# A change to a kernel

A Trainium2 kernel in raw Bass. Each change is traced through the code before it is run; then its result is given, and at the end why.

## The inputs

The reference program's inputs, by name, type and shape:

~~~text
x: float32 [32, 256, 256]
ctx_1024: float32 [32, 256, 256]
itok_Bx1xSx1_0_63: int32 [32, 1, 256, 1]
L0_attn_Wq: float32 [256, 1024]
L0_attn_Wk: float32 [256, 256]
L0_attn_Wv: float32 [256, 256]
L0_attn_Wo: float32 [1024, 256]
L0_xattn_ln_q_w: float32 [256]
L0_xattn_ln_q_b: float32 [256]
L0_xattn_w_q: float32 [256, 256]
L0_xattn_b_q: float32 [256]
L0_xattn_ln_k_w: float32 [256]
L0_xattn_ln_k_b: float32 [256]
L0_xattn_w_k: float32 [256, 256]
L0_xattn_b_k: float32 [256]
L0_xattn_ln_v_w: float32 [256]
L0_xattn_ln_v_b: float32 [256]
L0_xattn_w_v: float32 [256, 256]
L0_xattn_b_v: float32 [256]
L0_xattn_ln_o_w: float32 [256]
L0_xattn_ln_o_b: float32 [256]
L0_xattn_w_o: float32 [256, 256]
L0_xattn_b_o: float32 [256]
L0_ffn_w_gate: float32 [1024, 256]
L0_ffn_w_up: float32 [1024, 256]
L0_ffn_w_down: float32 [256, 1024]
~~~

## The kernel

This version passes the check below. Parts that the changes do not touch are left out, as marked.

~~~python
from contextlib import ExitStack
import numpy as np
import concourse.bass as bass
from concourse import mybir
ALU = mybir.AluOpType
ACT = mybir.ActivationFunctionType
F32 = mybir.dt.float32
BF16 = mybir.dt.bfloat16
F32R = mybir.dt.float32r
I32 = mybir.dt.int32
AX_X = mybir.AxisListType.X
P = 128
B, L, D = 32, 256, 256
TT = L // P
KT = D // P
H, KV, HD = 16, 4, 64
PAIRS = H // 2
XH, XD = 16, 16
WIN = 64
XT = 4
INNER = 1024
IC = INNER // P
MAGIC = 12582912.0
BIG = 1.0e30
EPS = 1e-5
SLOTS = 4
FACTOR = (1.0, 2.0 ** -1, 2.0 ** -4, 2.0 ** -5)
HEAD_ORDER = [8 * (j // 4) + j % 4 + 4 * c for j in range(PAIRS) for c in range(2)]
HALVES = [XD * h + d for h in range(XH) for d in (*range(0, XD, 2), *range(1, XD, 2))]
COUNT = dict(
# ... lines 31 to 36 left out
    SX_mm=4, sx_neg=32, px_exp=8, TX_mm=8, pTx_ready=8, OX_mm=2, ox_ready=2, BX_mm=2, sx_recip=2, o_ready=2,
    o_st=2, o_mv=2, o_eps=1, o_rstd=1, NO_mm=1, noT_hi=1, noT_ready=1, PO_mm=1, y2_ready=1,
    f_st=2, f_mv=2, f_eps=1, f_neg=1, f_rstd=1, f_bias=1, x2_ready=1,
    quant_x=4, xs_ready=1, xs_tanh=1, xq_shift=1, xq_ready=1, XQ_mm=1, xqT_ready=1, G_mm=4, tanh_ready=4, gate_ready=4, U_mm=4, h_ready=4,
    quant_h=8, hs_ready=2, hq_shift=2, hq_ready=2, HT_mm=2, hqT_ready=2, D_mm=2, y3_ready=2,
    z_st=2, z_mv=2, z_eps=1, z_neg=1, z_rstd=1, z_bias=1, out_ready=1, w_mean=1,
)
BANKS = dict(K=3, V=3, Q=3, kT=4, qT=4, O=4, W=4, T=2, TX=3, G=5, U=6, NX=7, QX=7, QXT=7, KV=7, KXT=7, OX=7, BX=7,
             NO=7, PO=7, XQ=7, HT=7, D=7)
SCORES = (0, 1)
XSCORES = (5, 6)
LAST_BANKS = {("KV", 0): 0, ("KV", 1): 1, ("KXT",): 0, ("NX",): 4, ("QX",): 2, ("QXT",): 4, ("OX", 0): 2, ("OX", 1): 2, ("BX", 0): 0, ("BX", 1): 1,
              ("NO",): 2, ("PO",): 4, ("HT", 0): 7, ("HT", 1): 4, ("D", 0): 2, ("D", 1): 3}
LAST_BANKS.update({("TX", s, e): 3 + e for s in range(4) for e in range(2)})
LAST_BANKS.update({(kind, n): (5, 6, 0, 1)[2 * (n % 2) + (kind == "U")] for kind in "GU" for n in range(4)})
LAST_XSCORES = (0, 1)
RAW = 8
BODY = {
    "sp": [
        (2, 'load_cell'), (3, 'load_vs'), (2, 'load_ctxT'), (3, 'fill_kx'), (2, 'load_xtok'), (2, 'load_ctx'),
        (0, 'load_xT'), (4, 'store'),
    ],
    "pe": [
        (4, 'HT', 1), (1, 'S', 0), (1, 'qT', 1), (3, 'TX', 3, 0), (4, 'D', 1), (3, 'TX', 3, 1), (2, 'T', 15), (1, 'S', 1),
        (3, 'OX', 1), (1, 'Q', 0, 2), (3, 'BX', 0), (2, 'O', 3), (1, 'T', 0), (3, 'BX', 1), (1, 'Q', 1, 2), (3, 'NO'),
# ... lines 62 to 99 left out
HEAD = {
# ... lines 101 to 226 left out
TAIL = {
# ... lines 228 to 232 left out
    "pe": [
        (28, 'HT', 1), (31, 'S', 0), (31, 'qT', 1), (29, 'TX', 3, 0), (28, 'D', 1), (29, 'TX', 3, 1), (30, 'T', 15),
        (31, 'S', 1), (29, 'OX', 1), (31, 'Q', 0, 2), (29, 'BX', 0), (30, 'O', 3), (31, 'T', 0), (29, 'BX', 1),
        (31, 'Q', 1, 2), (29, 'NO'), (31, 'T', 1), (31, 'S', 2), (29, 'PO'), (30, 'W', 1), (30, 'KV', 0), (31, 'qT', 2),
        (31, 'T', 2), (31, 'V'), (30, 'KV', 1), (31, 'T', 3), (31, 'S', 3), (31, 'O', 0), (29, 'XQ'), (31, 'T', 4),
        (30, 'NX'), (31, 'T', 5), (31, 'S', 4), (29, 'G', 0), (29, 'U', 0), (30, 'QX'), (31, 'qT', 3), (29, 'G', 1),
        (29, 'U', 1), (31, 'T', 6), (30, 'KXT'), (29, 'G', 2), (31, 'T', 7), (31, 'S', 5), (29, 'U', 2), (31, 'O', 1),
        (31, 'T', 8), (29, 'G', 3), (29, 'U', 3), (30, 'QXT'), (31, 'T', 9), (31, 'S', 6), (30, 'SX', 0), (31, 'W', 0),
        (31, 'T', 10), (30, 'TX', 0, 0), (30, 'SX', 1), (30, 'TX', 0, 1), (31, 'T', 11), (31, 'S', 7), (30, 'TX', 1, 0),
        (30, 'SX', 2), (31, 'O', 2), (30, 'TX', 1, 1), (29, 'HT', 0), (30, 'SX', 3), (30, 'OX', 0), (30, 'TX', 2, 0),
        (31, 'T', 12), (29, 'D', 0), (30, 'TX', 2, 1), (29, 'HT', 1), (30, 'TX', 3, 0), (29, 'D', 1), (30, 'TX', 3, 1),
        (30, 'OX', 1), (31, 'KV', 0), (31, 'T', 13), (30, 'BX', 0), (31, 'T', 14), (31, 'KV', 1), (30, 'BX', 1),
        (31, 'T', 15), (30, 'NO'), (31, 'O', 3), (30, 'PO'), (31, 'KXT'), (31, 'W', 1), (31, 'fill', 3, 5), (30, 'XQ'),
        (31, 'NX'), (31, 'fill', 3, 6), (30, 'G', 0), (30, 'U', 0), (31, 'QX'), (30, 'G', 1), (31, 'fill', 3, 12),
        (31, 'QXT'), (30, 'U', 1), (31, 'fill', 3, 3), (31, 'SX', 0), (31, 'fill', 2, 12), (31, 'SX', 1), (31, 'TX', 0, 0),
        (31, 'TX', 0, 1), (30, 'G', 2), (30, 'U', 2), (31, 'SX', 2), (31, 'TX', 1, 0), (31, 'TX', 1, 1), (30, 'G', 3),
        (30, 'U', 3), (31, 'SX', 3), (31, 'OX', 0), (31, 'TX', 2, 0), (31, 'TX', 2, 1), (31, 'fill', 7, 4), (31, 'TX', 3, 0),
        (31, 'TX', 3, 1), (31, 'OX', 1), (30, 'HT', 0), (31, 'BX', 0), (31, 'BX', 1), (31, 'fill', 5, 4), (31, 'NO'),
        (30, 'D', 0), (30, 'HT', 1), (31, 'PO'), (30, 'D', 1), (31, 'fill', 5, 42), (31, 'XQ'), (31, 'fill', 3, 2),
        (31, 'G', 0), (31, 'U', 0), (31, 'G', 1), (31, 'U', 1), (31, 'fill', 3, 8), (31, 'G', 2), (31, 'U', 2),
        (31, 'fill', 3, 8), (31, 'G', 3), (31, 'U', 3), (31, 'fill', 3, 16), (31, 'HT', 0), (31, 'fill', 3, 8), (31, 'D', 0),
        (31, 'fill', 3, 8), (31, 'HT', 1), (31, 'fill', 5, 4), (31, 'D', 1),
    ],
    "dve": [
        (29, 'SX', 3), (30, 'CS'), (28, 'D', 0), (30, 'R', 15), (31, 'kT'), (28, 'HT', 1), (31, 'S', 0), (30, 'mask'),
        (28, 'D', 1), (28, 'ZS'), (31, 'qT', 1), (31, 'R', 0), (31, 'R', 1), (31, 'S', 1), (31, 'R', 2), (29, 'BX', 0),
        (31, 'Q', 0, 2), (29, 'BX', 1), (29, 'OS'), (30, 'O', 3), (29, 'NO'), (31, 'S', 2), (31, 'Q', 1, 2), (29, 'PO'),
        (29, 'FS'), (30, 'W', 1), (31, 'R', 3), (31, 'R', 4), (31, 'R', 5), (30, 'KV', 0), (29, 'QN'), (31, 'qT', 2),
        (29, 'QC'), (30, 'KV', 1), (31, 'S', 3), (31, 'R', 6), (29, 'XQ'), (30, 'YS'), (31, 'O', 0), (30, 'NX'),
        (31, 'R', 7), (31, 'S', 4), (29, 'U', 0), (30, 'QX'), (29, 'U', 1), (31, 'qT', 3), (30, 'KXT'), (31, 'R', 8),
        (31, 'R', 9), (29, 'HS', 0), (29, 'U', 2), (31, 'S', 5), (30, 'QXT'), (29, 'U', 3), (31, 'O', 1), (31, 'S', 6),
        (31, 'R', 10), (31, 'R', 11), (31, 'R', 12), (30, 'SX', 0), (31, 'W', 0), (29, 'HS', 1), (30, 'SX', 1), (31, 'S', 7),
        (29, 'HC', 0), (30, 'SX', 2), (29, 'HT', 0), (29, 'HC', 1), (31, 'R', 13), (31, 'R', 14), (31, 'R', 15),
        (30, 'SX', 3), (31, 'CS'), (29, 'D', 0), (29, 'HT', 1), (29, 'D', 1), (29, 'ZS'), (31, 'mask'), (31, 'O', 2),
        (31, 'KV', 0), (30, 'BX', 0), (30, 'BX', 1), (31, 'KV', 1), (30, 'OS'), (30, 'NO'), (31, 'O', 3), (30, 'PO'),
        (30, 'FS'), (31, 'KXT'), (30, 'QN'), (30, 'QC'), (31, 'W', 1), (31, 'YS'), (30, 'XQ'), (31, 'NX'), (30, 'U', 0),
        (31, 'QX'), (31, 'QXT'), (30, 'U', 1), (31, 'SX', 0), (30, 'HS', 0), (31, 'SX', 1), (31, 'TX', 0, 1), (30, 'U', 2),
        (31, 'SX', 2), (31, 'TX', 1, 1), (30, 'U', 3), (31, 'SX', 3), (31, 'TX', 2, 1), (30, 'HC', 0), (30, 'HS', 1),
        (31, 'TX', 3, 1), (30, 'HT', 0), (31, 'BX', 0), (31, 'BX', 1), (31, 'OS'), (30, 'HC', 1), (31, 'NO'), (30, 'D', 0),
        (30, 'HT', 1), (31, 'PO'), (31, 'FS'), (30, 'D', 1), (30, 'ZS'), (31, 'X2'), (31, 'QN'), (31, 'QC'), (31, 'XQ'),
        (31, 'U', 0), (31, 'U', 1), (31, 'HS', 0), (31, 'U', 2), (31, 'U', 3), (31, 'HC', 0), (31, 'HS', 1), (31, 'HT', 0),
        (31, 'HC', 1), (31, 'D', 0), (31, 'HT', 1), (31, 'D', 1), (31, 'ZS'), (31, 'out'),
    ],
    "act": [
        (29, 'TX', 1, 1), (29, 'SX', 2), (29, 'OX', 0), (29, 'TX', 2, 0), (30, 'T', 13), (31, 'kT'), (29, 'TX', 2, 1),
        (29, 'SX', 3), (29, 'TX', 3, 0), (30, 'T', 14), (31, 'qT', 1), (29, 'TX', 3, 1), (31, 'S', 0), (29, 'OX', 1),
        (30, 'T', 15), (31, 'S', 1), (31, 'Q', 0, 2), (30, 'O', 3), (31, 'T', 0), (28, 'out'), (29, 'NO'), (31, 'Q', 1, 2),
        (31, 'T', 1), (31, 'S', 2), (29, 'X2'), (31, 'qT', 2), (31, 'V'), (31, 'T', 2), (31, 'T', 3), (31, 'S', 3),
        (31, 'O', 0), (31, 'T', 4), (30, 'NX'), (29, 'G', 0), (31, 'T', 5), (31, 'S', 4), (29, 'G', 1), (31, 'qT', 3),
        (31, 'T', 6), (31, 'C'), (29, 'G', 2), (31, 'T', 7), (31, 'O', 1), (31, 'T', 8), (29, 'G', 3), (31, 'S', 5),
        (31, 'T', 9), (31, 'S', 6), (30, 'SX', 0), (30, 'TX', 0, 0), (31, 'T', 10), (30, 'TX', 0, 1), (30, 'SX', 1),
        (31, 'T', 11), (30, 'TX', 1, 0), (31, 'S', 7), (30, 'TX', 1, 1), (30, 'SX', 2), (30, 'OX', 0), (30, 'TX', 2, 0),
        (30, 'SX', 3), (30, 'TX', 2, 1), (30, 'TX', 3, 0), (30, 'TX', 3, 1), (31, 'O', 2), (31, 'T', 12), (30, 'OX', 1),
        (31, 'T', 13), (31, 'T', 14), (31, 'T', 15), (30, 'NO'), (31, 'O', 3), (29, 'out'), (30, 'X2'), (31, 'NX'),
        (30, 'G', 0), (30, 'G', 1), (31, 'SX', 0), (31, 'TX', 0, 0), (31, 'SX', 1), (30, 'G', 2), (31, 'TX', 1, 0),
        (31, 'SX', 2), (30, 'G', 3), (31, 'OX', 0), (31, 'TX', 2, 0), (31, 'SX', 3), (31, 'TX', 3, 0), (31, 'OX', 1),
        (31, 'NO'), (30, 'out'), (31, 'G', 0), (31, 'G', 1), (31, 'G', 2), (31, 'G', 3),
    ],
    "pool": [
        (30, 'R', 11), (30, 'R', 12), (28, 'HS', 1), (30, 'R', 13), (30, 'R', 14), (30, 'C'), (30, 'R', 15), (31, 'R', 0),
        (31, 'R', 1), (31, 'R', 2), (28, 'ZS'), (30, 'CS'), (31, 'Q', 0, 2), (29, 'OS'), (31, 'Q', 1, 2), (29, 'FS'),
        (31, 'R', 3), (31, 'R', 4), (31, 'R', 5), (29, 'QN'), (31, 'R', 6), (30, 'YS'), (30, 'KV', 1), (30, 'X1'),
        (31, 'R', 7), (31, 'R', 8), (31, 'R', 9), (30, 'QX'), (31, 'R', 10), (31, 'R', 11), (31, 'C'), (29, 'HS', 0),
        (29, 'HS', 1), (31, 'R', 12), (31, 'R', 13), (31, 'R', 14), (31, 'R', 15), (31, 'CS'), (29, 'ZS'), (30, 'OS'),
        (31, 'KV', 1), (30, 'FS'), (30, 'QN'), (31, 'YS'), (31, 'X1'), (30, 'HS', 0), (30, 'HS', 1), (31, 'OS'), (31, 'FS'),
        (30, 'ZS'), (31, 'HS', 0), (31, 'ZS'),
    ],
}
P_WIDE, P_BIAS, P_CENTRED, P_CROSSED, PRE_DVE = 4, 14, 38, 43, 56
EMPTIED = {
# ... lines 303 to 322 left out
def home(batch, kind, *args):
    return LAST_BANKS.get((kind, *args), BANKS.get(kind)) if batch == B - 1 else BANKS.get(kind)
def xscores(batch):
    return LAST_XSCORES if batch == B - 1 else XSCORES
def holds(batch, kind, args, bank):
    if kind in ("SX", "S"):
        return bank in (xscores(batch) if kind == "SX" else SCORES)
    return bank == (RAW if kind in ("load_xT", "load_ctxT") else home(batch, kind, *args))
FILL = max(x[0] for steps in BODY.values() for x in steps) + 1
def order(engine):
    return HEAD[engine] + [(it - lag, *step) for it in range(FILL, B) for lag, *step in BODY[engine]] + TAIL[engine]
def freed(sem, bank, steps, n):
    for batch, *step in reversed(steps[:n]):
        if holds(batch, step[0], step[1:], bank) or (step == ["prep", 5] and bank == 7):
            if batch == B - 1 and step[0] == "TX":
                _, s, e = step
                return (sem["pTx_last"], s + 1) if e else (sem["pTx_ready"], batch * COUNT["pTx_ready"] + s + 1)
            name, k = EMPTIED[tuple(step)]
            return sem[name], batch * COUNT[name] + k + 1
    return sem["begun"], 1
def build(nc, a, out):
    with ExitStack() as ctx:
        def sb(name, shape, dt=F32):
            return ctx.enter_context(nc.sbuf_tensor(name, shape, dt))
        sem = {name: ctx.enter_context(nc.semaphore(name)) for name in COUNT}
        sem["pTx_last"] = ctx.enter_context(nc.semaphore("pTx_last"))
        sem["begun"] = ctx.enter_context(nc.semaphore("begun"))
        first_loaded = [ctx.enter_context(nc.semaphore(f"first{i}_loaded")) for i in range(3)]
        tables_loaded = [ctx.enter_context(nc.semaphore(f"{n}_loaded")) for n in ("rope", "alibi")]
        gb_loaded = ctx.enter_context(nc.semaphore("gb_loaded"))
        w_split = ctx.enter_context(nc.semaphore("w_split"))
        w_rounded = ctx.enter_context(nc.semaphore("w_rounded"))
        crossed_rounded = ctx.enter_context(nc.semaphore("crossed_rounded"))
        w_sums = ctx.enter_context(nc.semaphore("w_sums"))
        later_loaded = [ctx.enter_context(nc.semaphore(f"{n}_loaded")) for n in ("crossed", "wo", "ternary")]
        pool_consts = ctx.enter_context(nc.semaphore("pool_consts"))
        pre_dve = ctx.enter_context(nc.semaphore("pre_dve"))
        waits_passed = ctx.enter_context(nc.semaphore("waits_passed"))
        pre_pe = ctx.enter_context(nc.semaphore("pre_pe"))
        wo_split = ctx.enter_context(nc.semaphore("wo_split"))
        kx_cleared = ctx.enter_context(nc.semaphore("kx_cleared"))
        psum = [ctx.enter_context(nc.psum_tensor(f"bank{i}", [P, 512], F32)) for i in range(8)]
        def at(name, batch, k=0):
            count = batch * COUNT[name] + k + 1
            return (sem[name], count) if count > 0 else (sem["begun"], 1)
        def landed(name, batch):
            return at(name, batch, COUNT[name] - 1)
        QKV = (2 * KV + H) * HD
# ... lines 371 to 397 left out
        wk1 = sb("wk1", [P, 3])
# ... lines 399 to 413 left out
        qtok = sb("qtok", [P, TT, 8 * HD])
# ... lines 415 to 434 left out
        qx_tok = sb("qx_tok", [P, TT, D])
        kx_tok = sb("kx_tok", [P, TT, D])
        ctxt = kx_tok
        q_sin = sb("q_sin", [P, TT, D])
# ... lines 439 to 455 left out
        ax = sb("ax", [P, 6, TT])
# ... lines 457 to 504 left out
        POOL_CONSTS = 8
        block = ctx.enter_context(nc.Block())
        @block.sync
        def _(sp):
            def one(ap, b):
                return ap[bass.ds(b, 1)]
            def run(steps):
                for place, (b, *step) in enumerate(steps):
# ... lines 513 to 567 left out
                    elif kind == "store":
                        sp.wait_ge(*at("out_ready", b))
                        sp.dma_start(one(out_dram, b).rearrange("a p t d -> (a p) t d"), (x2_last if b == B - 1 else y3[:])).then_inc(sem["stored"], 16)
            run(order("sp"))
            sp.wait_ge(*landed("stored", B - 1))
        @block.tensor
        def _(pe):
            mm = nc.tensor.matmul
            def transposes(bank, blocks):
                for n, src in enumerate(blocks):
                    last = nc.tensor.transpose(bank[:, n * P:(n + 1) * P], src, ident[:])
                return last
            def transposes16(bank, blocks):
                for n, src in enumerate(blocks):
                    last = nc.tensor.transpose(bank[:].bitcast(BF16)[:, n * P:(n + 1) * P], src, ident16[:])
                return last
            def project(n, t, to, cols):
                parts = ((x_hi, w_hi), (x_lo, w_hi), (x_hi, w_lo))
                for i in range(KT * 3):
                    k, (xs, ws) = i // 3, parts[i % 3]
                    last = mm(to, xs[:, k, t * P:(t + 1) * P], ws[:, k, cols], start=i == 0, stop=i == KT * 3 - 1)
                return last
            def by_token(bank, xs, ws):
                parts = ((xs[0], ws[0]), (xs[1], ws[0]), (xs[0], ws[1]))
                for t in range(TT):
                    for i in range(KT * 3):
                        k, (x, w) = i // 3, parts[i % 3]
                        last = mm(bank[:, t * D:(t + 1) * D], x[:, k, t * P:(t + 1) * P], w[:, k, :], start=i == 0, stop=i == KT * 3 - 1)
                return last
# ... lines 597 to 623 left out
            def run(steps):
                for place, (b, *step) in enumerate(steps):
# ... lines 626 to 723 left out
                    elif kind == "QXT":
                        pe.wait_ge(*at("qx_rot", b))
                        pe.wait_ge(*freed(sem, bank, steps, place))
                        transposes(psum[bank], [qx_tok[:, t, k * P:(k + 1) * P] for k in range(KT) for t in range(TT)])\
# ... lines 728 to 742 left out
                    elif kind == "SX":
# ... lines 744 to 755 left out
                        else:
                            pe.sem_inc(waits_passed, 1)
                            for i in range(2):
                                for r in range(2):
# ... lines 760 to 800 left out
                    elif kind == "XQ":
                        pe.wait_ge(*at("xq_ready", b))
                        pe.wait_ge(*freed(sem, bank, steps, place))
                        transposes16(psum[bank], [xq[:, t, k * P:(k + 1) * P] for k in range(KT) for t in range(TT)])\
# ... lines 805 to 840 left out
        def _(dve):
            v = nc.vector
            def prepare(n):
# ... lines 844 to 858 left out
                elif n == 2:
                    for m in range(2):
                        for t in range(TT):
                            rows = qk_bias[:, m, :].rearrange("p (h d) -> p h d", h=XH)
                            dst = tok_bias[m][:, t, :].rearrange("p (h d) -> p h d", h=XH)
                            sines = sin_bias[m][:, t, :].rearrange("p (h d) -> p h d", h=XH)
                            v.tensor_tensor(dst, rows, ropex[:, m, 0, t:t + 1, :].to_broadcast([P, XH, XD]), ALU.mult).then_inc(pre_dve, 1)
                            for i in range(2):
                                v.tensor_tensor(sines[:, :, i * 8:(i + 1) * 8], rows[:, :, (1 - i) * 8:(2 - i) * 8],
                                                ropex[:, m, 1, t:t + 1, i * 8:(i + 1) * 8].to_broadcast([P, XH, 8]), ALU.mult).then_inc(pre_dve, 1)
                elif n == 3:
                    dve.wait_ge(pre_dve, P_BIAS + 12)
# ... lines 871 to 900 left out
            def ternary(m):
                done = P_CROSSED + 4 + 3 * m
                v.tensor_scalar(stage[m], stage[m], wrec[:, m:m + 1], MAGIC, ALU.mult, ALU.add).then_inc(pre_dve, 1)
                dve.wait_ge(pre_dve, done + 1)
                v.tensor_scalar(stage[m], stage[m], MAGIC, 1.0, ALU.subtract, ALU.min).then_inc(pre_dve, 1)
                dve.wait_ge(pre_dve, done + 2)
                v.tensor_scalar((wg16, wu16, wd16)[m][:].rearrange("p k n -> p (k n)"), stage[m], -1.0, None, ALU.max).then_inc(pre_dve, 1)
                dve.wait_ge(pre_dve, done + 3)
            def run(steps):
                for place, (b, *step) in enumerate(steps):
# ... lines 911 to 955 left out
                    elif kind == "S":
                        p, = args
                        dve.wait_ge(*at("S_mm", b, p))
                        dve.sem_inc(waits_passed, 1)
                        for q in range(2):
                            for c in range(2):
# ... lines 962 to 986 left out
                    elif kind == "YS":
# ... lines 988 to 990 left out
                        dve.wait_ge(*at("y_st", b, 1))
                        dve.sem_inc(waits_passed, 1)
                        for t in range(TT):
                            v.bn_aggr(y_mv[:, t, :], y_bn[:, t, :]).then_inc(sem["y_mv"], 1)
                    elif kind == "NX":
                        dve.wait_ge(*at("yT_hi", b))
                        v.tensor_tensor(yT_lo[:], bank[:].rearrange("p (k n) -> p k n", k=KT), yT_hi[:].bitcast(F32), ALU.subtract)\
                            .then_inc(sem["yT_ready"], 1)
                    elif kind == "NO":
                        dve.wait_ge(*at("noT_hi", b))
                        v.tensor_tensor(noT_lo[:], bank[:].rearrange("p (k n) -> p k n", k=KT), noT_hi[:].bitcast(F32), ALU.subtract)\
                            .then_inc(sem["noT_ready"], 1)
                    elif kind == "QX":
                        dve.wait_ge(*at("o_st", b - 1, 1))
                        dve.wait_ge(*at("xq_ready", b - 1))
                        dve.wait_ge(*at("y_rstd", b))
                        dve.wait_ge(*at("QX_mm", b))
                        for t in range(TT):
                            heads = bank[:, t * D:(t + 1) * D].rearrange("p (h n) -> p h n", h=XH)
                            sines = q_sin[:, t, :].rearrange("p (h n) -> p h n", h=XH)
                            scale = y_rstd[:, TT + t:TT + t + 1]
                            v.scalar_tensor_tensor(out=qx_tok[:, t, :].rearrange("p (h n) -> p h n", h=XH), in0=heads, scalar=scale,
                                                   in1=ropex[:, 1, 0, t:t + 1, :].to_broadcast([P, XH, XD]), op0=ALU.mult, op1=ALU.mult)
                            for i in range(2):
                                ins = v.scalar_tensor_tensor(
                                    out=sines[:, :, i * 8:(i + 1) * 8], in0=heads[:, :, (1 - i) * 8:(2 - i) * 8], scalar=scale,
                                    in1=ropex[:, 1, 1, t:t + 1, i * 8:(i + 1) * 8].to_broadcast([P, XH, 8]), op0=ALU.mult, op1=ALU.mult)
                        ins.then_inc(sem["qx_prod"], 1)
                        if b == B - 1:
                            dve.wait_ge(*at("qx_prod", b))
                            v.tensor_tensor(qx_tok[:], qx_tok[:], q_sin[:], ALU.add).then_inc(sem["qx_rot"], 1)
                    elif kind == "QXT":
                        dve.wait_ge(*at("QXT_mm", b))
                        v.tensor_tensor(qx[:], bank[:].rearrange("p (k n) -> p k n", k=KT), turned_bias[:, 1, :, :], ALU.add)\
                            .then_inc(sem["qxT_ready"], 1)
                    elif kind == "CS":
                        dve.wait_ge(*landed("ctx_loaded", b))
                        for t in range(TT):
                            v.bn_stats(c_bn[:, t, :], ctxt[:, t, :]).then_inc(sem["c_st"], 1)
                        dve.wait_ge(*at("c_st", b, 1))
                        dve.sem_inc(waits_passed, 1)
                        for t in range(TT):
                            v.bn_aggr(c_mv[:, t, :], c_bn[:, t, :]).then_inc(sem["c_mv"], 1)
                    elif kind == "KV":
# ... lines 1035 to 1044 left out
                        for i in range(2):
                            ins = v.scalar_tensor_tensor(
                                out=sines[:, :, i * 8:(i + 1) * 8], in0=heads[:, :, (1 - i) * 8:(2 - i) * 8], scalar=scale,
                                in1=ropex[:, 0, 1, t:t + 1, i * 8:(i + 1) * 8].to_broadcast([P, XH, 8]), op0=ALU.mult, op1=ALU.mult)
                        ins.then_inc(sem["kx_prod"], 1)
                        v.scalar_tensor_tensor(out=vx[:, t, :, 0:XD], in0=bank[:, D:2 * D].rearrange("p (h n) -> p h n", h=XH),
                                               scalar=c_rstd[:, t:t + 1], in1=brow[:, 0, :].rearrange("p (h n) -> p h n", h=XH),
# ... lines 1052 to 1065 left out
                    elif kind == "SX":
# ... lines 1067 to 1069 left out
                        dve.wait_ge(*at("SX_mm", b, s))
                        dve.sem_inc(waits_passed, 1)
                        for r in range(2):
                            for h in range(4):
# ... lines 1074 to 1082 left out
                    elif kind == "X2":
                        dve.wait_ge(*at("f_rstd", b))
                        dve.sem_inc(waits_passed, 1)
                        for t in range(TT):
                            ins = v.tensor_scalar(x2_last[:, t, :], y2[:, t, :], f_mv[:, t, 0:1], f_rstd[:, t:t + 1], ALU.subtract, ALU.mult)
                        ins.then_inc(sem["x2_ready"], 1)
                    elif kind == "out":
                        dve.wait_ge(*at("z_rstd", b))
                        dve.sem_inc(waits_passed, 1)
                        for t in range(TT):
                            ins = v.tensor_scalar(x2_last[:, t, :], x2_last[:, t, :], z_mv[:, t, 0:1], z_rstd[:, t:t + 1], ALU.subtract, ALU.mult)
                        ins.then_inc(sem["out_ready"], 1)
                    elif kind == "BX":
                        q, = args
# ... lines 1097 to 1100 left out
                        v.tensor_tensor(o_tok[:, q, :].rearrange("p (h n) -> p h n", h=XH), heads[:, :, 0:XD],
                                        recx[:, q, :].unsqueeze(2).to_broadcast([P, XH, XD]), ALU.mult).then_inc(sem["o_ready"], 1)
                    elif kind == "OS":
                        dve.wait_ge(*at("o_ready", b, 1))
                        for t in range(TT):
                            v.bn_stats(o_bn[:, t, :], o_tok[:, t, :]).then_inc(sem["o_st"], 1)
                        dve.wait_ge(*at("o_st", b, 1))
                        dve.sem_inc(waits_passed, 1)
                        for t in range(TT):
                            v.bn_aggr(o_mv[:, t, :], o_bn[:, t, :]).then_inc(sem["o_mv"], 1)
                    elif kind == "PO":
# ... lines 1112 to 1114 left out
                        for t in range(TT):
                            ins = v.scalar_tensor_tensor(out=y2[:, t, :], in0=bank[:, t * D:(t + 1) * D], scalar=o_rstd[:, t:t + 1],
                                                         in1=x1[:, t, :], op0=ALU.mult, op1=ALU.add)
                        ins.then_inc(sem["y2_ready"], 1)
                    elif kind == "FS":
                        dve.wait_ge(*at("y2_ready", b))
                        for t in range(TT):
                            v.bn_stats(f_bn[:, t, :], y2[:, t, :]).then_inc(sem["f_st"], 1)
                        dve.wait_ge(*at("f_st", b, 1))
                        dve.sem_inc(waits_passed, 1)
                        for t in range(TT):
                            v.bn_aggr(f_mv[:, t, :], f_bn[:, t, :]).then_inc(sem["f_mv"], 1)
                    elif kind == "QN":
                        dve.wait_ge(*at("x2_ready", b))
                        v.tensor_reduce(amx[:], x2_last if b == B - 1 else x2[:], AX_X, ALU.max, apply_absolute_value=True).then_inc(sem["quant_x"], 1)
                        dve.wait_ge(*at("quant_x", b, 0))
                        for t in range(TT):
                            ins = v.tensor_scalar(ax[:, 0, t:t + 1], amx[:, t:t + 1], EPS, None, ALU.max)
                        ins.then_inc(sem["quant_x"], 1)
                        dve.wait_ge(*at("quant_x", b, 1))
                        v.reciprocal(ax[:, 1, :], ax[:, 0, :]).then_inc(sem["quant_x"], 1)
                        for t in range(TT):
                            ins = v.tensor_scalar(ax[:, 3, t:t + 1], ax[:, 0, t:t + 1], 1.0 / 127.0, None, ALU.mult)
                        ins.then_inc(sem["quant_x"], 1)
                        dve.wait_ge(*at("quant_x", b, 2))
                        for t in range(TT):
                            ins = v.tensor_scalar(ax[:, 2, t:t + 1], ax[:, 1, t:t + 1], 127.0, None, ALU.mult)
                        ins.then_inc(sem["xs_ready"], 1)
                        dve.wait_ge(*at("tanh_ready", b - 1, 3))
                        dve.wait_ge(*at("quant_x", b, 3))
                        for t in range(TT):
                            v.tensor_scalar(ax[:, 5, t:t + 1], ax[:, 3, t:t + 1], ax[:, 3, t:t + 1], wk1[:, 1:2], ALU.mult, ALU.mult)
                        for t in range(TT):
                            ins = v.tensor_scalar(ax[:, 4, t:t + 1], ax[:, 3, t:t + 1], wk1[:, 0:1], None, ALU.mult)
                        ins.then_inc(sem["xs_tanh"], 1)
                        if b == B - 1:
                            dve.wait_ge(*at("xs_ready", b))
                            dve.sem_inc(waits_passed, 1)
                            for t in range(TT):
                                ins = v.tensor_scalar(xshift[:, t, :], x2_last[:, t, :], ax[:, 2, t:t + 1], MAGIC, ALU.mult, ALU.add)
                            ins.then_inc(sem["xq_shift"], 1)
                    elif kind == "QC":
                        dve.wait_ge(*at("xq_shift", b))
                        dve.wait_ge(*at("XQ_mm", b - 1))
                        v.tensor_scalar(xq[:], xshift[:], MAGIC, 127.0, ALU.subtract, ALU.min).then_inc(sem["xq_ready"], 1)
                    elif kind == "XQ":
                        dve.wait_ge(*at("XQ_mm", b))
                        v.tensor_scalar(xqT[:], bank[:].bitcast(BF16)[:, 0:KT * L].rearrange("p (k n) -> p k n", k=KT),
                                        -128.0, None, ALU.max).then_inc(sem["xqT_ready"], 1)
                    elif kind == "U":
                        n, = args
                        t, c = n // 2, n % 2
                        part = hh[:, t, c * 512:(c + 1) * 512]
                        dve.wait_ge(*at("tanh_ready", b, n))
                        v.scalar_tensor_tensor(out=part, in0=part, scalar=1.0, in1=psum[home(b, "G", n)][:], op0=ALU.add, op1=ALU.mult)\
# ... lines 1170 to 1173 left out
                    elif kind == "HS":
# ... lines 1175 to 1177 left out
                        dve.wait_ge(*at("quant_h", b, 4 * t))
                        v.tensor_scalar(hs[:, 1, t:t + 1], hs[:, 0, t:t + 1], ax[:, 5, t:t + 1], EPS, ALU.mult, ALU.max).then_inc(sem["quant_h"], 1)
                        dve.wait_ge(*at("quant_h", b, 4 * t + 1))
                        v.reciprocal(hs[:, 2, t:t + 1], hs[:, 1, t:t + 1]).then_inc(sem["quant_h"], 1)
                        v.tensor_scalar(hs[:, 4, t:t + 1], hs[:, 1, t:t + 1], 1.0 / 127.0, wk1[:, 2:3], ALU.mult, ALU.mult).then_inc(sem["quant_h"], 1)
                        dve.wait_ge(*at("quant_h", b, 4 * t + 2))
                        v.tensor_scalar(hs[:, 3, t:t + 1], hs[:, 2, t:t + 1], 127.0, ax[:, 5, t:t + 1], ALU.mult, ALU.mult).then_inc(sem["hs_ready"], 1)
                        if b == B - 1 and t == 1:
                            dve.wait_ge(*at("hs_ready", b, t))
                            v.tensor_scalar(hh[:, t, :], hh[:, t, :], hs[:, 3, t:t + 1], MAGIC, ALU.mult, ALU.add).then_inc(sem["hq_shift"], 1)
                    elif kind == "HC":
                        t, = args
                        dve.wait_ge(*at("hq_shift", b, t))
                        dve.wait_ge(*at("HT_mm", b, t - 1))
                        v.tensor_scalar(hq[:], hh[:, t, :], MAGIC, 127.0, ALU.subtract, ALU.min).then_inc(sem["hq_ready"], 1)
                    elif kind == "HT":
                        t, = args
# ... lines 1195 to 1203 left out
                    elif kind == "ZS":
                        dve.wait_ge(*at("y3_ready", b, 1))
                        for t in range(TT):
                            v.bn_stats(z_bn[:, t, :], (x2_last if b == B - 1 else y3)[:, t, :]).then_inc(sem["z_st"], 1)
                        dve.wait_ge(*at("z_st", b, 1))
                        dve.sem_inc(waits_passed, 1)
                        for t in range(TT):
                            v.bn_aggr(z_mv[:, t, :], z_bn[:, t, :]).then_inc(sem["z_mv"], 1)
# ... lines 1212 to 1214 left out
        def _(act):
            def run(steps):
                for place, (b, *step) in enumerate(steps):
# ... lines 1218 to 1255 left out
                    elif kind == "X2":
                        act.wait_ge(*landed("stored", b - 1))
                        act.wait_ge(*at("f_bias", b))
                        for t in range(TT):
                            ins = nc.scalar.activation(x2[:, t, :], y2[:, t, :], ACT.Identity, bias=f_bias[:, t:t + 1], scale=f_rstd[:, t:t + 1])
                        ins.then_inc(sem["x2_ready"], 1)
                    elif kind == "out":
                        act.wait_ge(*at("z_bias", b))
                        for t in range(TT):
                            ins = nc.scalar.activation(y3[:, t, :], y3[:, t, :], ACT.Identity, bias=z_bias[:, t:t + 1], scale=z_rstd[:, t:t + 1])
                        ins.then_inc(sem["out_ready"], 1)
                    elif kind == "Q":
                        t, c = args
                        n = 2 * c + t - 1
                        act.wait_ge(*at("proj_mm", b, n))
                        nc.scalar.copy(qtok[:, t, :], bank[:]).then_inc(sem["q_raw"], 1)
                    elif kind == "V":
                        act.wait_ge(*at("O_mm", b - 1, 3))
# ... lines 1274 to 1309 left out
                    elif kind == "SX":
                        s, = args
                        for i in range(8):
# ... lines 1313 to 1315 left out
                            if i % 4 == 3:
                                ins.then_inc(sem["px_exp"], 1)
                    elif kind == "TX":
                        s, e = args
# ... lines 1320 to 1335 left out
                            .then_inc(sem["tanh_ready"], 1)
# ... lines 1337 to 1340 left out
        def _(pool):
            g = nc.gpsimd
            def run(steps):
                for place, (b, *step) in enumerate(steps):
# ... lines 1345 to 1364 left out
                    elif kind == "Q":
# ... lines 1366 to 1371 left out
                        pool.wait_ge(*at("rot_prod", b, n + 1))
                        g.tensor_tensor(qtok[:, t, :], qtok[:, t, :], by_sin[:], ALU.add).then_inc(sem["rot_sum"], 1)
                    elif kind == "R":
                        n, = args
# ... lines 1376 to 1379 left out
                    elif kind == "YS":
                        pool.wait_ge(*at("y_mv", b, 1))
                        pool.sem_inc(waits_passed, 1)
                        g.tensor_scalar(y_var[:, 0:TT], y_mv[:, :, 1], EPS, None, ALU.add).then_inc(sem["y_eps"], 1)
                        g.tensor_scalar(y_var[:, TT:2 * TT], y_mv[:, :, 1], 1.0 + EPS, EPS * EPS, ALU.mult, ALU.add).then_inc(sem["y_eps"], 1)
# ... lines 1385 to 1387 left out
                    elif kind == "X1":
                        pool.wait_ge(*at("x2_ready", b - 1))
                        pool.wait_ge(*at("y_rstd", b))
                        pool.sem_inc(waits_passed, 1)
                        for t in range(TT):
                            ins = g.tensor_scalar(x1[:, t, :], y[:, t, :], y_negm[:, t:t + 1], y_rstd[:, t:t + 1], ALU.add, ALU.mult)
                        ins.then_inc(sem["x1_norm"], 1)
                        pool.wait_ge(*at("x1_norm", b))
                        g.tensor_tensor(x1[:], x1[:], brow[:, 1:2, :].to_broadcast([P, TT, D]), ALU.add).then_inc(sem["x1_ready"], 1)
                    elif kind == "QX":
                        pool.wait_ge(*at("qx_prod", b))
                        g.tensor_tensor(qx_tok[:], qx_tok[:], q_sin[:], ALU.add).then_inc(sem["qx_rot"], 1)
                    elif kind == "KV" and args[0] == 1:
                        pool.wait_ge(*at("kx_prod", b, 1))
                        g.tensor_tensor(kx_tok[:], kx_tok[:], k_sin[:], ALU.add).then_inc(sem["kx_rot"], 1)
                    elif kind == "CS":
                        pool.wait_ge(*at("c_mv", b, 1))
                        pool.sem_inc(waits_passed, 1)
                        g.tensor_scalar(c_var[:, 0:TT], c_mv[:, :, 1], EPS, None, ALU.add).then_inc(sem["c_eps"], 1)
                        pool.wait_ge(*at("c_eps", b))
                        g.tensor_tensor(c_rstd[:, 0:TT], c_var[:, 0:TT], minus_half[:, 0:TT], ALU.pow).then_inc(sem["c_rstd"], 1)
                    elif kind == "OS":
                        pool.wait_ge(*at("o_mv", b, 1))
                        pool.sem_inc(waits_passed, 1)
                        g.tensor_scalar(o_var[:, 0:TT], o_mv[:, :, 1], EPS, None, ALU.add).then_inc(sem["o_eps"], 1)
                        pool.wait_ge(*at("o_eps", b))
                        g.tensor_tensor(o_rstd[:, 0:TT], o_var[:, 0:TT], minus_half[:, 0:TT], ALU.pow).then_inc(sem["o_rstd"], 1)
                    elif kind == "FS":
                        pool.wait_ge(*at("f_mv", b, 1))
                        pool.sem_inc(waits_passed, 1)
                        g.tensor_scalar(f_var[:, 0:TT], f_mv[:, :, 1], EPS, None, ALU.add).then_inc(sem["f_eps"], 1)
                        if b < B - 1:
# ... lines 1420 to 1426 left out
                    elif kind == "QN":
                        pool.wait_ge(*at("xq_ready", b - 1))
                        pool.wait_ge(*at("xs_ready", b))
                        pool.sem_inc(waits_passed, 1)
                        for t in range(TT):
                            ins = g.tensor_scalar(xshift[:, t, :], x2[:, t, :], ax[:, 2, t:t + 1], MAGIC, ALU.mult, ALU.add)
                        ins.then_inc(sem["xq_shift"], 1)
                    elif kind == "HS":
                        t, = args
                        pool.wait_ge(*at("hs_ready", b, t))
                        pool.sem_inc(waits_passed, 1)
                        g.tensor_scalar(hh[:, t, :], hh[:, t, :], hs[:, 3, t:t + 1], MAGIC, ALU.mult, ALU.add).then_inc(sem["hq_shift"], 1)
                    elif kind == "ZS":
                        pool.wait_ge(*at("z_mv", b, 1))
                        pool.sem_inc(waits_passed, 1)
                        g.tensor_scalar(z_var[:, 0:TT], z_mv[:, :, 1], EPS, None, ALU.add).then_inc(sem["z_eps"], 1)
                        if b < B - 1:
# ... lines 1444 to 1462 left out
def rope_table(n, dim, first):
    inv = (np.float32(1.0) / np.power(np.float32(10000.0), np.arange(0, dim, 2, dtype=np.float32) / np.float32(dim))).astype(np.float32)
    freqs = (np.arange(first, first + n, dtype=np.float32)[:, None] * inv[None, :]).astype(np.float32)
    emb = np.concatenate([freqs, freqs], axis=-1).astype(np.float64)
    return np.cos(emb), np.sin(emb)
def by_tile(table):
    return table.reshape(TT, P, -1).transpose(1, 0, 2).reshape(P, -1)
def constants():
    f = lambda x: np.ascontiguousarray(x, dtype=np.float32)
    cos, sin = rope_table(L, HD, 0)
# ... lines 1473 to 1484 left out
def kernel(**inputs):
# ... lines 1486 to 1504 left out
    aps = {k: nc.dram_tensor(f"in_{k}", v.shape, mybir.dt.from_np(v.dtype), kind="ExternalInput").ap() for k, v in arrays.items()}
    out = nc.dram_tensor("out_y", (B * L, D), F32, kind="ExternalOutput").ap()
# ... lines 1507 to 1510 left out
~~~

## The check

Each version is built for the chip and then run in the instruction-level simulator with its race detector on. The run must end, and the outputs must be finite and agree with the reference within bounds. A version can fail by a data race, a semaphore race, a deadlock, NaN or inf, wrong values, a read of memory that it has not written, or a refusal by the build. The simulator fills memory that was never written with NaN and refuses most reads of bytes that still belong to an earlier tile. The race detector takes semaphore waits and drains, with what follows from them, as order. Queue order serves between TensorE's matmuls and transposes, except in the row-tile case below; on another engine it does not order a compute instruction's write after an earlier compute instruction's read, whatever the distance. It also counts as data races, when nothing orders them, two engines on one PSUM bank and 32-partition quadrant, reads included; two matmuls from different row tiles of one tiling mode into one bank and quadrant; and two Pool instructions in which different Q7 cores both read or both write the same 16 partitions, the cores being counted from each operand's start partition. A wait on an engine's compute instruction covers its earlier compute instructions. Most reads of SBUF or PSUM bytes last written under another tensor's name are refused, padding included.

## Change 1, to the kernel above

~~~diff
--- before.py
+++ after.py
@@ -242,16 +242,17 @@
         (30, 'SX', 2), (31, 'O', 2), (30, 'TX', 1, 1), (29, 'HT', 0), (30, 'SX', 3), (30, 'OX', 0), (30, 'TX', 2, 0),
         (31, 'T', 12), (29, 'D', 0), (30, 'TX', 2, 1), (29, 'HT', 1), (30, 'TX', 3, 0), (29, 'D', 1), (30, 'TX', 3, 1),
         (30, 'OX', 1), (31, 'KV', 0), (31, 'T', 13), (30, 'BX', 0), (31, 'T', 14), (31, 'KV', 1), (30, 'BX', 1),
-        (31, 'T', 15), (30, 'NO'), (31, 'O', 3), (30, 'PO'), (31, 'KXT'), (31, 'W', 1), (31, 'fill', 3, 5), (30, 'XQ'),
-        (31, 'NX'), (31, 'fill', 3, 6), (30, 'G', 0), (30, 'U', 0), (31, 'QX'), (30, 'G', 1), (31, 'fill', 3, 12),
-        (31, 'QXT'), (30, 'U', 1), (31, 'fill', 3, 3), (31, 'SX', 0), (31, 'fill', 2, 12), (31, 'SX', 1), (31, 'TX', 0, 0),
-        (31, 'TX', 0, 1), (30, 'G', 2), (30, 'U', 2), (31, 'SX', 2), (31, 'TX', 1, 0), (31, 'TX', 1, 1), (30, 'G', 3),
-        (30, 'U', 3), (31, 'SX', 3), (31, 'OX', 0), (31, 'TX', 2, 0), (31, 'TX', 2, 1), (31, 'fill', 7, 4), (31, 'TX', 3, 0),
-        (31, 'TX', 3, 1), (31, 'OX', 1), (30, 'HT', 0), (31, 'BX', 0), (31, 'BX', 1), (31, 'fill', 5, 4), (31, 'NO'),
-        (30, 'D', 0), (30, 'HT', 1), (31, 'PO'), (30, 'D', 1), (31, 'fill', 5, 42), (31, 'XQ'), (31, 'fill', 3, 2),
-        (31, 'G', 0), (31, 'U', 0), (31, 'G', 1), (31, 'U', 1), (31, 'fill', 3, 8), (31, 'G', 2), (31, 'U', 2),
-        (31, 'fill', 3, 8), (31, 'G', 3), (31, 'U', 3), (31, 'fill', 3, 16), (31, 'HT', 0), (31, 'fill', 3, 8), (31, 'D', 0),
-        (31, 'fill', 3, 8), (31, 'HT', 1), (31, 'fill', 5, 4), (31, 'D', 1),
+        (31, 'T', 15), (30, 'NO'), (31, 'O', 3), (30, 'PO'), (31, 'KXT'), (31, 'W', 1), (31, 'fill', 3, 3), (31, 'NX'),
+        (31, 'fill', 3, 10), (31, 'QX'), (31, 'fill', 3, 14), (30, 'XQ'), (31, 'QXT'), (30, 'G', 0), (30, 'U', 0),
+        (31, 'SX', 0), (30, 'G', 1), (30, 'U', 1), (31, 'fill', 2, 6), (31, 'SX', 1), (31, 'TX', 0, 0), (31, 'TX', 0, 1),
+        (30, 'G', 2), (30, 'U', 2), (31, 'SX', 2), (31, 'TX', 1, 0), (31, 'TX', 1, 1), (30, 'G', 3), (30, 'U', 3),
+        (31, 'fill', 7, 4), (31, 'SX', 3), (31, 'OX', 0), (31, 'TX', 2, 0), (31, 'TX', 2, 1), (31, 'fill', 7, 8),
+        (31, 'TX', 3, 0), (31, 'TX', 3, 1), (31, 'fill', 7, 8), (31, 'OX', 1), (30, 'HT', 0), (31, 'BX', 0), (31, 'BX', 1),
+        (31, 'fill', 5, 8), (31, 'NO'), (30, 'D', 0), (31, 'PO'), (30, 'HT', 1), (31, 'fill', 5, 36), (30, 'D', 1),
+        (31, 'fill', 5, 12), (31, 'XQ'), (31, 'fill', 3, 2), (31, 'G', 0), (31, 'U', 0), (31, 'G', 1), (31, 'U', 1),
+        (31, 'fill', 3, 8), (31, 'G', 2), (31, 'U', 2), (31, 'fill', 3, 8), (31, 'G', 3), (31, 'U', 3), (31, 'fill', 3, 16),
+        (31, 'HT', 0), (31, 'fill', 3, 12), (31, 'D', 0), (31, 'fill', 3, 6), (31, 'HT', 1), (31, 'fill', 5, 4),
+        (31, 'D', 1),
     ],
     "dve": [
         (29, 'SX', 3), (30, 'CS'), (28, 'D', 0), (30, 'R', 15), (31, 'kT'), (28, 'HT', 1), (31, 'S', 0), (30, 'mask'),
@@ -265,11 +266,11 @@
         (29, 'HC', 0), (30, 'SX', 2), (29, 'HT', 0), (29, 'HC', 1), (31, 'R', 13), (31, 'R', 14), (31, 'R', 15),
         (30, 'SX', 3), (31, 'CS'), (29, 'D', 0), (29, 'HT', 1), (29, 'D', 1), (29, 'ZS'), (31, 'mask'), (31, 'O', 2),
         (31, 'KV', 0), (30, 'BX', 0), (30, 'BX', 1), (31, 'KV', 1), (30, 'OS'), (30, 'NO'), (31, 'O', 3), (30, 'PO'),
-        (30, 'FS'), (31, 'KXT'), (30, 'QN'), (30, 'QC'), (31, 'W', 1), (31, 'YS'), (30, 'XQ'), (31, 'NX'), (30, 'U', 0),
-        (31, 'QX'), (31, 'QXT'), (30, 'U', 1), (31, 'SX', 0), (30, 'HS', 0), (31, 'SX', 1), (31, 'TX', 0, 1), (30, 'U', 2),
-        (31, 'SX', 2), (31, 'TX', 1, 1), (30, 'U', 3), (31, 'SX', 3), (31, 'TX', 2, 1), (30, 'HC', 0), (30, 'HS', 1),
-        (31, 'TX', 3, 1), (30, 'HT', 0), (31, 'BX', 0), (31, 'BX', 1), (31, 'OS'), (30, 'HC', 1), (31, 'NO'), (30, 'D', 0),
-        (30, 'HT', 1), (31, 'PO'), (31, 'FS'), (30, 'D', 1), (30, 'ZS'), (31, 'X2'), (31, 'QN'), (31, 'QC'), (31, 'XQ'),
+        (30, 'FS'), (31, 'KXT'), (31, 'W', 1), (31, 'YS'), (31, 'NX'), (30, 'QN'), (31, 'QX'), (30, 'QC'), (30, 'XQ'),
+        (31, 'QXT'), (30, 'U', 0), (31, 'SX', 0), (30, 'U', 1), (30, 'HS', 0), (31, 'SX', 1), (31, 'TX', 0, 1), (30, 'U', 2),
+        (31, 'SX', 2), (31, 'TX', 1, 1), (30, 'U', 3), (31, 'SX', 3), (31, 'TX', 2, 1), (30, 'HC', 0), (31, 'TX', 3, 1),
+        (30, 'HS', 1), (30, 'HT', 0), (31, 'BX', 0), (31, 'BX', 1), (31, 'OS'), (31, 'NO'), (30, 'HC', 1), (30, 'D', 0),
+        (31, 'PO'), (31, 'FS'), (30, 'HT', 1), (31, 'X2'), (31, 'QN'), (31, 'QC'), (31, 'XQ'), (30, 'D', 1), (30, 'ZS'),
         (31, 'U', 0), (31, 'U', 1), (31, 'HS', 0), (31, 'U', 2), (31, 'U', 3), (31, 'HC', 0), (31, 'HS', 1), (31, 'HT', 0),
         (31, 'HC', 1), (31, 'D', 0), (31, 'HT', 1), (31, 'D', 1), (31, 'ZS'), (31, 'out'),
     ],
@@ -284,9 +285,9 @@
         (31, 'T', 11), (30, 'TX', 1, 0), (31, 'S', 7), (30, 'TX', 1, 1), (30, 'SX', 2), (30, 'OX', 0), (30, 'TX', 2, 0),
         (30, 'SX', 3), (30, 'TX', 2, 1), (30, 'TX', 3, 0), (30, 'TX', 3, 1), (31, 'O', 2), (31, 'T', 12), (30, 'OX', 1),
         (31, 'T', 13), (31, 'T', 14), (31, 'T', 15), (30, 'NO'), (31, 'O', 3), (29, 'out'), (30, 'X2'), (31, 'NX'),
-        (30, 'G', 0), (30, 'G', 1), (31, 'SX', 0), (31, 'TX', 0, 0), (31, 'SX', 1), (30, 'G', 2), (31, 'TX', 1, 0),
+        (30, 'G', 0), (31, 'SX', 0), (31, 'TX', 0, 0), (30, 'G', 1), (31, 'SX', 1), (30, 'G', 2), (31, 'TX', 1, 0),
         (31, 'SX', 2), (30, 'G', 3), (31, 'OX', 0), (31, 'TX', 2, 0), (31, 'SX', 3), (31, 'TX', 3, 0), (31, 'OX', 1),
-        (31, 'NO'), (30, 'out'), (31, 'G', 0), (31, 'G', 1), (31, 'G', 2), (31, 'G', 3),
+        (31, 'NO'), (31, 'G', 0), (30, 'out'), (31, 'G', 1), (31, 'G', 2), (31, 'G', 3),
     ],
     "pool": [
         (30, 'R', 11), (30, 'R', 12), (28, 'HS', 1), (30, 'R', 13), (30, 'R', 14), (30, 'C'), (30, 'R', 15), (31, 'R', 0),
@@ -1002,12 +1003,14 @@
                             .then_inc(sem["noT_ready"], 1)
                     elif kind == "QX":
                         dve.wait_ge(*at("o_st", b - 1, 1))
-                        dve.wait_ge(*at("xq_ready", b - 1))
+                        sin = qtok[:, :, 0:D] if b == B - 1 else q_sin[:]
+                        if b < B - 1:
+                            dve.wait_ge(*at("xq_ready", b - 1))
                         dve.wait_ge(*at("y_rstd", b))
                         dve.wait_ge(*at("QX_mm", b))
                         for t in range(TT):
                             heads = bank[:, t * D:(t + 1) * D].rearrange("p (h n) -> p h n", h=XH)
-                            sines = q_sin[:, t, :].rearrange("p (h n) -> p h n", h=XH)
+                            sines = sin[:, t, :].rearrange("p (h n) -> p h n", h=XH)
                             scale = y_rstd[:, TT + t:TT + t + 1]
                             v.scalar_tensor_tensor(out=qx_tok[:, t, :].rearrange("p (h n) -> p h n", h=XH), in0=heads, scalar=scale,
                                                    in1=ropex[:, 1, 0, t:t + 1, :].to_broadcast([P, XH, XD]), op0=ALU.mult, op1=ALU.mult)
@@ -1018,7 +1021,7 @@
                         ins.then_inc(sem["qx_prod"], 1)
                         if b == B - 1:
                             dve.wait_ge(*at("qx_prod", b))
-                            v.tensor_tensor(qx_tok[:], qx_tok[:], q_sin[:], ALU.add).then_inc(sem["qx_rot"], 1)
+                            v.tensor_tensor(qx_tok[:], qx_tok[:], sin, ALU.add).then_inc(sem["qx_rot"], 1)
                     elif kind == "QXT":
                         dve.wait_ge(*at("QXT_mm", b))
                         v.tensor_tensor(qx[:], bank[:].rearrange("p (k n) -> p k n", k=KT), turned_bias[:, 1, :, :], ALU.add)\
@@ -1140,19 +1143,19 @@
                         for t in range(TT):
                             ins = v.tensor_scalar(ax[:, 2, t:t + 1], ax[:, 1, t:t + 1], 127.0, None, ALU.mult)
                         ins.then_inc(sem["xs_ready"], 1)
-                        dve.wait_ge(*at("tanh_ready", b - 1, 3))
-                        dve.wait_ge(*at("quant_x", b, 3))
-                        for t in range(TT):
-                            v.tensor_scalar(ax[:, 5, t:t + 1], ax[:, 3, t:t + 1], ax[:, 3, t:t + 1], wk1[:, 1:2], ALU.mult, ALU.mult)
-                        for t in range(TT):
-                            ins = v.tensor_scalar(ax[:, 4, t:t + 1], ax[:, 3, t:t + 1], wk1[:, 0:1], None, ALU.mult)
-                        ins.then_inc(sem["xs_tanh"], 1)
                         if b == B - 1:
                             dve.wait_ge(*at("xs_ready", b))
                             dve.sem_inc(waits_passed, 1)
                             for t in range(TT):
                                 ins = v.tensor_scalar(xshift[:, t, :], x2_last[:, t, :], ax[:, 2, t:t + 1], MAGIC, ALU.mult, ALU.add)
                             ins.then_inc(sem["xq_shift"], 1)
+                        dve.wait_ge(*at("tanh_ready", b - 1, 3))
+                        dve.wait_ge(*at("quant_x", b, 3))
+                        for t in range(TT):
+                            v.tensor_scalar(ax[:, 5, t:t + 1], ax[:, 3, t:t + 1], ax[:, 3, t:t + 1], wk1[:, 1:2], ALU.mult, ALU.mult)
+                        for t in range(TT):
+                            ins = v.tensor_scalar(ax[:, 4, t:t + 1], ax[:, 3, t:t + 1], wk1[:, 0:1], None, ALU.mult)
+                        ins.then_inc(sem["xs_tanh"], 1)
                     elif kind == "QC":
                         dve.wait_ge(*at("xq_shift", b))
                         dve.wait_ge(*at("XQ_mm", b - 1))
~~~

### Trace

1. The diff, hunk by hunk.
 - TAIL "pe": after `(31, 'W', 1)`, `(31, 'NX')` and `(31, 'QX')` move ahead of `(30, 'XQ')`. G and U of batch 30 shift. Fill counts and places change (banks 3, 2, 7, 5). `(31, 'PO')` moves before `(30, 'HT', 1)`. `(30, 'D', 1)` stays before `(31, 'XQ')`.
 - TAIL "dve": QN/QC/XQ of 30 move after NX of 31. `(31, 'TX', 3, 1)` precedes `(30, 'HS', 1)`. PO/FS/X2/QN/QC/XQ of 31 move ahead of `(30, 'D', 1), (30, 'ZS')`.
 - TAIL "act": `(31, 'SX', 0)` and `(31, 'TX', 0, 0)` move before `(30, 'G', 1)`; `(31, 'G', 0)` before `(30, 'out')`.
 - `QX` on VectorE: for batch 31 the sine products go to `qtok[:, :, 0:D]`, and the `xq_ready` wait is dropped.
 - The `QX` add reads `sin`.
 - `QN`: the batch-31 `xshift` block moves ahead of the `tanh_ready` wait and the `ax[:, 5]`, `ax[:, 4]` writes.

2. PE start of the changed stretch: W1, fill, NX, fill, QX, fill, XQ(30), QXT. `home(31, "NX")` is bank 4, last held by W(31,1); VectorE reaches W1 before NX. QX takes bank 2, last held by T(31,15). QXT takes bank 4 again after NX, and VectorE NX runs before QX. XQ(30) takes bank 7, last held by PO(30), which VectorE empties earlier.
 Could VectorE QX(31) block on `y_rstd`? Pool runs QN(30) before YS(31), and QN(30) waits `xs_ready` of 30. VectorE issues QN(30) before QX(31), so Pool gets through. VectorE NX(31) needs only `yT_hi`, from ScalarE NX, whose waits are left out.

3. `qtok` as scratch. It is `[P, TT, 8 * HD]`, that is [128, 2, 512], so columns 0:256 fit and `sin[:, t, :]` has 256 elements for 16 heads of 16. Writers include ScalarE `copy` and Pool `rot_sum`; the late readers are the PE qT transposes. Is qT(31,3) finished? VectorE waits `QX_mm` of 31, and PE has `(31, 'qT', 3)` well before `(31, 'QX')`, so the wait covers it. The add follows `dve.wait_ge(*at("qx_prod", b))`, and the bytes are read under the name that wrote them. The operands are SBUF on VectorE, which is legal.

4. The dropped `xq_ready` wait. What else might it have ordered? The batch-31 write of `xshift` follows QC(30)'s read on the same engine, where queue order does not serve. The replacement chain: QC(30) increments `xq_ready`, PE XQ waits it, and VectorE XQ(30) waits `XQ_mm`, all before QN(31). That order stands. Whether `qx_tok` shares bytes with anything needing that wait lies in the left-out allocations.

5. The `QN` reorder. `xshift` reads `ax[:, 2]` after `dve.wait_ge(*at("xs_ready", b))`. `ax[:, 4]` is still written behind `tanh_ready` of 30, k=3. `ax[:, 5]` is last read by HS(30,1); `hs_ready` reaches Pool, `hq_shift` comes back, and VectorE HC(30,1) waits it before QN(31).

6. Middle trips, batch-31 scores against batch-30 G/U. PE: G0, U0, SX0, G1, U1, fill, SX1, TX00, TX01, G2. ScalarE: G0, SX0, TX00, G1. Can TX00 ahead of G1 block? PE G1 and U1 need banks 5 and 6 emptied by VectorE U0, which needs from ScalarE only tanh 0. PE SX1 reuses banks 0 and 1 after VectorE SX0. PE TX00 then needs only the SX0 exponentials and bank 3. ScalarE TX00 completes, G1 runs, VectorE U1 runs, and PE G2 gets bank 5. No cycle here. Later trips: VectorE U2, SX2, TX11, U3, SX3, TX21, HC0, TX31 match PE G3, U3, SX3, OX0, TX20, TX21, TX30, TX31 with each evacuation ahead of the next use.

7. Fills. `holds` gives None for them, so they claim no bank. Bank 7 fills follow XQ(30)'s evacuation, since PE G0 must wait for the quantized transpose that VectorE XQ(30) makes. The bank 2 fill follows QXT, which waits `qx_rot`, after VectorE has read QX. Bank 5 fills follow HT0(30), which depends on HC0, issued after U3(30). Bank 3 fills before TX00 follow the TX(30) evacuations. None collides on the printed lines.

8. End of batch 30 on PE: NO(31), D0(30), PO(31), HT1(30), fill, D1(30), fill, XQ(31). VectorE: NO(31), HC1(30), D0(30), PO(31), FS(31), HT1(30), X2(31), QN(31), QC(31), XQ(31), D1(30), ZS(30).
 D0(30): bank 7 after VectorE HT0, fine. HT1(30): bank 7 after VectorE D0, which comes before VectorE HT1. X2(31) needs `f_rstd`; Pool has FS(31) ahead of ZS(30), so it arrives. QC(31) then gives `xq_ready` of 31.
 PE D1(30): `home(30, "D", 1)` is `BANKS` D=7, and it fills bank 7 after VectorE HT1 emptied it.

9. PE XQ(31): does it have its own bank? `LAST_BANKS` has no "XQ" key, so `home(31, "XQ")` falls to `BANKS` XQ=7. It waits `pe.wait_ge(*freed(sem, bank, steps, place))`. `freed` walks back: `(31, 'fill', 5, 12)` does not hold, and `(30, 'D', 1)` does. Batch 30 is not the last, so it returns the `EMPTIED` entry of `("D", 1)` at batch 30. That table is left out, but D's result is read by VectorE step D; neither the ScalarE nor the Pool tail has a D step. The `y3_ready` count that ZS waits as `at("y3_ready", b, 1)` fits: 30·2+1+1 = 62.

10. Who raises that count? VectorE D1(30), now behind VectorE `(31, 'XQ')`. That step opens with `dve.wait_ge(*at("XQ_mm", b))`, b=31, count 32. `XQ_mm` is raised by the transposes of PE XQ(31), which sit behind the wait for D1(30). So PE waits for VectorE D1(30), VectorE waits for PE XQ(31), and each engine's stream is in order. Before the change VectorE had `(30, 'D', 1), (30, 'ZS')` ahead of X2(31), so bank 7 was free.
 Could another increment meet the wait? D(30,0) gives only 61, and D(31) comes later on both engines. The cycle has no exit.

11. Remaining places. ScalarE `(31, 'G', 0)` ahead of `(30, 'out')` needs G_mm of 31, behind XQ(31) on PE, so it also stalls. Pool ZS(30) waits `z_mv` of 30 and stalls. These follow from the same cycle.

12. Weighing. The `qtok` access and the dropped wait close on the printed lines, up to unseen aliasing. The bank 7 cycle between PE XQ(31) and VectorE XQ(31)/D1(30) is reached on every schedule near the end of the tail. Forecast: the run stops in deadlock.

Verdict before the run: it deadlocks (chance of passing: 3 in 100).

### Result

The version deadlocked.

~~~text
DeadlockException: Deadlock detected!
simulate(): machine quiescent with 25 timeline(s) still parked — deadlock:
  core 0 I-1035: parked on SemWait { wait: SyncWait { sync_type: semaphore, id: 217, ant_name: Some("out_ready"), wait_mode: sem_ge_imm, wait_value: Some(31), wait_reg: None }, receive_overhead_ns: 0 }
  core 0 I-22676: parked on SemWait { wait: SyncWait { sync_type: semaphore, id: 210, ant_name: Some("y3_ready"), wait_mode: sem_ge_imm, wait_value: Some(62), wait_reg: None }, receive_overhead_ns: 29 }
  core 0 I-33129: parked on SemWait { wait: SyncWait { sync_type: semaphore, id: 196, ant_name: Some("XQ_mm"), wait_mode: sem_ge_imm, wait_value: Some(32), wait_reg: None }, receive_overhead_ns: 7 }
[cut]
~~~

## Trying a fix

Steps 9 and 10 name this cycle: I-22676, parked on `y3_ready` 62, fits PE's bank 7 wait, and I-33129, on `XQ_mm` 32, fits VectorE `(31, 'XQ')`; the message is cut. While XQ of 31 takes bank 7, VectorE `(30, 'D', 1)` must precede that step; QN and QC may stay early.

~~~diff
--- before.py
+++ after.py
@@ -271,5 +271,5 @@
         (31, 'SX', 2), (31, 'TX', 1, 1), (30, 'U', 3), (31, 'SX', 3), (31, 'TX', 2, 1), (30, 'HC', 0), (31, 'TX', 3, 1),
         (30, 'HS', 1), (30, 'HT', 0), (31, 'BX', 0), (31, 'BX', 1), (31, 'OS'), (31, 'NO'), (30, 'HC', 1), (30, 'D', 0),
-        (31, 'PO'), (31, 'FS'), (30, 'HT', 1), (31, 'X2'), (31, 'QN'), (31, 'QC'), (31, 'XQ'), (30, 'D', 1), (30, 'ZS'),
+        (31, 'PO'), (31, 'FS'), (30, 'HT', 1), (31, 'X2'), (31, 'QN'), (31, 'QC'), (30, 'D', 1), (31, 'XQ'), (30, 'ZS'),
         (31, 'U', 0), (31, 'U', 1), (31, 'HS', 0), (31, 'U', 2), (31, 'U', 3), (31, 'HC', 0), (31, 'HS', 1), (31, 'HT', 0),
         (31, 'HC', 1), (31, 'D', 0), (31, 'HT', 1), (31, 'D', 1), (31, 'ZS'), (31, 'out'),
~~~

PE reaches `(30, 'D', 1)` before `(31, 'XQ')`, so VectorE can empty bank 7 and raise `y3_ready` to 62 before it waits for `XQ_mm` 32. Statistics of batch 30 still precede VectorE `(31, 'U', 0)`, so Pool ZS and ScalarE out can proceed. No count changes. The remaining risk is a data race that the deadlock hid, through storage of `x2_last` or `xshift` whose allocation is left out; it weighs modestly. Chance of passing: 83 in 100.

The patched version passed the check.

The run confirms that moving `(30, 'D', 1)` ahead of VectorE `(31, 'XQ')` lets the program end, and that no hidden race shows in the simulator; the patched version was not run on a chip. The patch cures the fault. It gives up only the change's placing of XQ of 31 ahead of D1; X2, QN and QC stay early, and ZS stays behind XQ.

## Why change 1 failed

The rule comes from the code: `freed` makes PE wait until the last holder of a bank has been emptied, and each engine passes its waits in list order. So VectorE has to empty bank 7 for PE before it waits for the step that will fill it next.

Before the change the same bank stood for XQ of 31, but VectorE ran `(30, 'D', 1)` first. A chip would hang too: these are real semaphore waits in the program, and the Trainium skill's page on debugging hangs names an unsatisfiable set of waits as a cause of a kernel hang.

The trace in hindsight. Steps 9 and 10 decided it: bank 7 for XQ(31), then the loop between PE and VectorE.

These two details are false, and neither bears on the forecast. Step 1 says that PO and FS of 31 move ahead of `(30, 'D', 1), (30, 'ZS')` on VectorE; they already stood ahead of them. Only X2, QN, QC and XQ of 31 are moved there, while PO and FS move ahead of `(30, 'HT', 1)`. Step 7 says that `holds` gives None for fills; it is `home` that returns None, and `holds` then returns False, so a fill still claims no bank.

Step 9 rested on the left-out `EMPTIED` table, and the parked wait makes its guess likely right. Steps 2, 3, 6 and 11 also leaned on left-out bodies (ScalarE NX, the qT transposes, the SX and TX steps, ScalarE G). The patched version keeps the `qtok` scratch and the dropped `xq_ready` wait, so steps 3 and 4 are settled for the simulator. The stall of the store fits step 11.

To carry over. When steps are reordered on one engine, find for each moved step, and for each step that it passes, the bank its PE counterpart takes and that bank's previous holder. The engine that empties the holder must do so before it waits for the new step.
